# A change to a kernel

A Trainium2 kernel in Tile. Each change is traced through the code before it is run; then its result is given, and at the end why.

## The kernel

This version passes the check below.

~~~python
from contextlib import ExitStack
import concourse.bass as bass
import concourse.tile as tile
from concourse import mybir
from concourse.masks import make_identity
from concourse._compat import with_exitstack
F32 = mybir.dt.float32
I32 = mybir.dt.int32
AF = mybir.ActivationFunctionType
ALU = mybir.AluOpType
AX = mybir.AxisListType
ET = mybir.EngineType
PSUM = bass.MemoryType.PSUM
EPS = 1e-5
HEADS = 16
DH = 64
BIG = 3.0e38
@with_exitstack
def kernel_body(
    ctx: ExitStack,
    tc: tile.TileContext,
    x: bass.AP,
    lat_ctx: bass.AP,
    g_xattn: bass.AP,
    g_ffn: bass.AP,
    ln_m_g: bass.AP,
    ln_m_b: bass.AP,
    ln_l_g: bass.AP,
    ln_l_b: bass.AP,
    wq: bass.AP,
    wkv: bass.AP,
    wout: bass.AP,
    gate_w: bass.AP,
    w1: bass.AP,
    b1: bass.AP,
    w2: bass.AP,
    b2: bass.AP,
    out: bass.AP,
):
    nc = tc.nc
    P = 128
    B, S, D = x.shape
    SC = lat_ctx.shape[1]
    INNER = wq.shape[1]
    E, _, FF = w1.shape
    KD = D // P
    NF = FF // P
    NP = HEADS // 2
    CC = 3
    CP = SC // CC
    NK = SC + S
    T = B * S
    CAP = T
    PADS = E * CAP
    NSLOT = 2 * T // P + E - 1
    C = D + 4
    RG = 4
    chunks = [(c * CP, CP) for c in range(CC)] + [(SC, S)]
    NCK = 4
    KC = (NK + NCK - 1) // NCK
    NKP = NCK * KC
    keys = [(c * KC, min(KC, NK - c * KC)) for c in range(NCK)]
    NG = NP // 2
    outf = out.rearrange("b s d -> (b s) d")
    const = ctx.enter_context(tc.tile_pool(name="const", bufs=1))
    dram = ctx.enter_context(tc.tile_pool(name="dram", bufs=1, space=bass.MemoryType.DRAM))
    acc = dram.tile([T + P, D], F32, name="acc")
    xg = dram.tile([E * CAP + P, C], F32, name="xg")
    b1d = dram.tile([E, P, NF], F32, name="b1d")
    ident = const.tile([P, P], F32, name="ident")
    make_identity(nc, ident)
    nhalf = const.tile([P, 4], F32, name="nhalf")
    nc.gpsimd.memset(nhalf, -0.5)
    rank = const.tile([P, E], F32, name="rank")
    for e in range(E):
        nc.gpsimd.memset(rank[:, e : e + 1], float(E - e))
    eoff = const.tile([P, E], F32, name="eoff")
    for e in range(E):
        nc.gpsimd.memset(eoff[:, e : e + 1], float(e * CAP))
    ones = const.tile([P, P], F32, name="ones")
    nc.gpsimd.memset(ones, 1.0)
    before = const.tile([P, P], F32, name="before")
    nc.gpsimd.memset(before, 1.0)
    nc.gpsimd.affine_select(
        out=before,
        in_=before,
        pattern=[[1, P]],
        compare_op=ALU.is_gt,
        fill=0.0,
        base=0,
        channel_multiplier=-1,
    )
    tok = const.tile([S, B], I32, name="tok")
    nc.gpsimd.iota(tok, pattern=[[S, B]], base=0, channel_multiplier=1)
    pad = const.tile([P, C], F32, name="pad")
    nc.gpsimd.memset(pad, 0.0)
    nc.gpsimd.iota(
        pad[:, D + 1 : D + 2].bitcast(I32), pattern=[[0, 1]], base=T, channel_multiplier=1
    )
    lg = const.tile([S, B, E], F32, name="lg")
    macc = const.tile([S, E], F32, name="macc")
    nc.gpsimd.memset(macc, 0.0)
    tg = const.tile([P, 2], F32, name="tg")
    nc.sync.dma_start(tg[:, 0:1], g_xattn.partition_broadcast(P))
    nc.sync.dma_start(tg[:, 1:2], g_ffn.partition_broadcast(P))
    nc.scalar.activation(tg, tg, AF.Tanh)
    lnrows = const.tile([4 * KD, P], F32, name="lnrows")
    for n, v in enumerate((ln_m_g, ln_m_b, ln_l_g, ln_l_b)):
        nc.sync.dma_start(lnrows[n * KD : (n + 1) * KD, :], v.rearrange("(k p) -> k p", p=P))
    b1rows = const.tile([E * NF, P], F32, name="b1rows")
    gw_sb = const.tile([P, KD, E], F32, name="gw_sb")
    lnT = const.tile([P, 4 * KD], F32, name="lnT")
    b1T = const.tile([P, E * NF], F32, name="b1T")
    def fill(n):
        q = CAP // P
        rows = xg[n * CAP : (n + 1) * CAP, :].rearrange("(q p) c -> p q c", p=P)
        nc.sync.dma_start(rows, pad.unsqueeze(1).to_broadcast([P, q, C]))
    with ExitStack() as at:
        wp = at.enter_context(tc.tile_pool(name="wattn", bufs=1))
        io = at.enter_context(tc.tile_pool(name="io", bufs=3))
        small = at.enter_context(tc.tile_pool(name="small", bufs=3))
        proj = at.enter_context(tc.tile_pool(name="proj", bufs=2))
        rows = at.enter_context(tc.tile_pool(name="rows", bufs=2))
        rt = at.enter_context(tc.tile_pool(name="rt", bufs=2))
        soft = at.enter_context(tc.tile_pool(name="soft", bufs=2))
        ps_m = at.enter_context(tc.tile_pool(name="ps_m", bufs=4, space=PSUM))
        ps_s = at.enter_context(tc.tile_pool(name="ps_s", bufs=2, space=PSUM))
        wq_sb = wp.tile([P, KD, INNER], F32, name="wq_sb")
        wkv_sb = wp.tile([P, KD, 2 * INNER], F32, name="wkv_sb")
        wo_sb = wp.tile([P, NP, D], F32, name="wo_sb")
        xin, cin = {}, {}
        kvT, qT, kT, vv = {}, {}, {}, {}
        outT, lat = {}, {}
        def load(b):
            xin[b] = io.tile([S, 1, D], F32, tag="xin", name=f"xin_{b}", bufs=6)
            nc.sync.dma_start(xin[b][:, 0, :], x[b])
            cin[b] = io.tile([CP, CC, D], F32, tag="cin", name=f"cin_{b}")
            nc.sync.dma_start(cin[b], lat_ctx[b].rearrange("(p c) d -> p c d", c=CC))
        def stat(st, mv, c, src):
            nc.vector.bn_stats(st[:, c, :], src)
            nc.vector.bn_aggr(mv[:, c, :], st[:, c, :])
        def ln_parts(b):
            st = small.tile([CP, CC + 1, 6], F32, tag="stc", name=f"stc_{b}")
            mv = small.tile([CP, CC + 1, 2], F32, tag="mvc", name=f"mvc_{b}")
            rs = small.tile([CP, CC + 2], F32, tag="rsc", name=f"rsc_{b}")
            def latents():
                stat(st[:S], mv[:S], CC, xin[b][:, 0, :])
                gp = nc.gpsimd
                ve = small.tile([CP, CC + 2], F32, tag="vec", name=f"vec_{b}")
                gp.tensor_scalar(ve[:, :CC], mv[:, :CC, 1], EPS, None, ALU.add)
                gp.tensor_tensor(rs[:, :CC], ve[:, :CC], nhalf[:CP, :CC], ALU.pow)
                v, r = mv[:S, CC, 1:2], rs[:S, CC : CC + 1]
                e1, e2 = ve[:S, CC : CC + 1], ve[:S, CC + 1 :]
                gp.tensor_scalar(e1, v, EPS, None, ALU.add)
                gp.tensor_tensor(r, e1, nhalf[:S, :1], ALU.pow)
                gp.tensor_tensor(e2, v, r, ALU.mult)
                gp.tensor_tensor(e2, e2, r, ALU.mult)
                gp.tensor_scalar(e2, e2, EPS, None, ALU.add)
                gp.tensor_tensor(e1, e2, nhalf[:S, :1], ALU.pow)
                gp.tensor_tensor(rs[:S, CC + 1 :], r, e1, ALU.mult)
            def apply(dst, src, rows, c, r):
                nc.vector.tensor_scalar(
                    dst, src, mv[:rows, c, 0:1], rs[:rows, r : r + 1], ALU.subtract, ALU.mult
                )
            def latents_apply():
                lat[b] = io.tile([S, 1, D], F32, tag="lat", name=f"lat_{b}", bufs=2)
                apply(lat[b][:, 0, :], xin[b][:, 0, :], S, CC, CC + 1)
            first = [lambda c=c: stat(st, mv, c, cin[b][:, c, :]) for c in range(CC)]
            then = [
                lambda c=c: apply(cin[b][:, c, :], cin[b][:, c, :], CP, c, c) for c in range(CC)
            ]
            return first + [latents], then + [latents_apply]
        def turn(b, k):
            if b % 2 == 0 and k == 0:
                kvT[b // 2] = proj.tile([P, KD, 2, NK], F32, tag="kvT", name=f"kvT_{b}")
            ps = ps_m.tile([P, 512], F32, tag="m", name=f"ps_turn_{b}_{k}")
            for c, (o, n) in enumerate(chunks):
                src = cin[b][:, c, :] if c < CC else lat[b][:, 0, :]
                nc.tensor.transpose(
                    ps[:, o : o + n], src[:, k * P : (k + 1) * P], ident[:n, :n]
                )
            dst = kvT[b // 2][:, k, b % 2, :]
            for lo, hi, v in ((0, SC, 0), (SC, NK, 2)):
                nc.scalar.activation(
                    dst[:, lo:hi],
                    ps[:, lo:hi],
                    AF.Identity,
                    bias=lnT[:, (v + 1) * KD + k : (v + 1) * KD + k + 1],
                    scale=lnT[:, v * KD + k : v * KD + k + 1],
                )
        def q_unit(g, i):
            if i == 0:
                qT[g] = proj.tile([P, NP, 2, S], F32, tag="qT", name=f"qT_{g}")
            ps = ps_m.tile([P, 2, S], F32, tag="m", name=f"ps_q_{g}_{i}")
            for k in range(KD):
                nc.tensor.matmul(
                    ps,
                    lhsT=wq_sb[:, k, i * P : (i + 1) * P],
                    rhs=kvT[g][:, k, :, SC:NK],
                    start=(k == 0),
                    stop=(k == KD - 1),
                )
            nc.scalar.mul(qT[g][:, i], ps, DH**-0.5)
        def k_unit(b, i):
            ps = ps_m.tile([P, 512], F32, tag="m", name=f"ps_k_{b}_{i}")
            for k in range(KD):
                nc.tensor.matmul(
                    ps[:, :NK],
                    lhsT=wkv_sb[:, k, i * P : (i + 1) * P],
                    rhs=kvT[b // 2][:, k, b % 2, :],
                    start=(k == 0),
                    stop=(k == KD - 1),
                )
            kT[b, i] = proj.tile([P, NK], F32, tag="kT", name=f"kT_{b}_{i}", bufs=9)
            nc.scalar.copy(kT[b, i], ps[:, :NK])
        def v_unit(b, h, c):
            if c == 0:
                vv[b, h] = proj.tile([KC, NCK, 512], F32, tag="vv", name=f"vv_{b}_{h}")
            o, n = keys[c]
            ps = ps_m.tile([P, 512], F32, tag="m", name=f"ps_v_{b}_{h}_{c}")
            for k in range(KD):
                nc.tensor.matmul(
                    ps[:n],
                    lhsT=kvT[b // 2][:, k, b % 2, o : o + n],
                    rhs=wkv_sb[:, k, INNER + h * 512 : INNER + (h + 1) * 512],
                    start=(k == 0),
                    stop=(k == KD - 1),
                )
            nc.scalar.copy(vv[b, h][:n, c, :], ps[:n])
        pss, nmx, ex, sm, exT = {}, {}, {}, {}, {}
        def scores(n):
            b, s = divmod(n, NG)
            for i in (2 * s, 2 * s + 1):
                ps = ps_s.tile([S, 2, 512], F32, tag="s", name=f"ps_s_{b}_{i}")
                for j in range(2):
                    r = slice(j * DH, (j + 1) * DH)
                    nc.tensor.matmul(
                        ps[:, j, :NK],
                        lhsT=qT[b // 2][r, i, b % 2, :],
                        rhs=kT[b, i][r, :],
                        start=True,
                        stop=True,
                    )
                pss[b, i] = ps
            for i in (2 * s, 2 * s + 1):
                nmx[b, i] = soft.tile([S, 2], F32, tag="nmx", name=f"nmx_{b}_{i}", bufs=4)
                nc.vector.tensor_reduce(
                    nmx[b, i], pss[b, i][:, :, :NK], AX.X, ALU.max, negate=True
                )
        def exps(n, p):
            b, s = divmod(n, NG)
            i = 2 * s + p
            ps = pss.pop((b, i))
            t = soft.tile([S, 2, NKP], F32, tag="ex", name=f"ex_{b}_{i}", bufs=4)
            nc.gpsimd.memset(t[:, :, NK:], 0.0)
            sm[b, i] = soft.tile([S, 2], F32, tag="sm", name=f"sm_{b}_{i}", bufs=4)
            for j in range(2):
                nc.scalar.activation(
                    t[:, j, :NK],
                    ps[:, j, :NK],
                    AF.Exp,
                    bias=nmx[b, i][:, j : j + 1],
                    accum_out=sm[b, i][:, j : j + 1],
                )
            ex[b, i] = t
        def norm(n, p):
            b, s = divmod(n, NG)
            i = 2 * s + p
            rc = soft.tile([S, 2], F32, tag="rc", name=f"rc_{b}_{i}", bufs=4)
            nc.vector.reciprocal(rc, sm.pop((b, i)))
            for j in range(2):
                nc.vector.tensor_scalar_mul(
                    ex[b, i][:, j, :NK], ex[b, i][:, j, :NK], rc[:, j : j + 1]
                )
        def turn_attn(n, h):
            b, s = divmod(n, NG)
            i, j = 2 * s + h // 2, h % 2
            ps = ps_m.tile([KC, NCK, S], F32, tag="m", name=f"ps_t_{b}_{i}_{j}")
            for c in range(NCK):
                nc.tensor.transpose(
                    ps[:, c, :], ex[b, i][:, j, c * KC : (c + 1) * KC], ident[:S, :S]
                )
            exT[b, i, j] = soft.tile([KC, NCK, S], F32, tag="exT", name=f"exT_{b}_{i}_{j}", bufs=6)
            nc.vector.tensor_copy(exT[b, i, j], ps)
        def attend(n):
            b, s = divmod(n, NG)
            if s == 0:
                outT[b] = soft.tile([P, NP, S], F32, tag="outT", name=f"outT_{b}")
            ps = ps_m.tile([P, 2, S], F32, tag="m", name=f"ps_o_{b}_{s}")
            for p in range(2):
                i = 2 * s + p
                for c, (_, m) in enumerate(keys):
                    for j in range(2):
                        h = 2 * i + j
                        nc.tensor.matmul(
                            ps[j * DH : (j + 1) * DH, p, :],
                            lhsT=vv[b, h // 8][:m, c, (h % 8) * DH : (h % 8 + 1) * DH],
                            rhs=exT[b, i, j][:m, c, :],
                            start=(c == 0),
                            stop=(c == NCK - 1),
                        )
            nc.scalar.copy(outT[b][:, 2 * s : 2 * s + 2, :], ps)
        xr, sel, topv = {}, {}, {}
        ps_p, rsx, mvx, x1, ps_xn, xT = {}, {}, {}, {}, {}, {}
        def project(b):
            g, j = divmod(b, RG)
            if j == 0:
                xr[g] = rows.tile([S, RG, 2, C], F32, tag="xr", name=f"xr_{g}")
                nc.gpsimd.memset(xr[g][:, :, :, D + 2 :], 0.0)
            ps_p[b] = ps_m.tile([S, D], F32, tag="m", name=f"ps_p_{b}")
            for i in range(NP):
                nc.tensor.matmul(
                    ps_p[b],
                    lhsT=outT[b][:, i, :],
                    rhs=wo_sb[:, i, :],
                    start=(i == 0),
                    stop=(i == NP - 1),
                )
        def residual(b):
            x1[b] = io.tile([S, D], F32, tag="x1", name=f"x1_{b}", bufs=2)
            nc.vector.scalar_tensor_tensor(
                x1[b], ps_p.pop(b), tg[:S, 0:1], xin[b][:, 0, :], ALU.mult, ALU.add
            )
            nc.sync.dma_start(acc[b * S : (b + 1) * S, :], x1[b])
            st = small.tile([S, 1, 6], F32, tag="stx", name=f"stx_{b}")
            mvx[b] = small.tile([S, 1, 2], F32, tag="mvx", name=f"mvx_{b}")
            stat(st, mvx[b], 0, x1[b])
            ve = small.tile([S, 1], F32, tag="vex", name=f"vex_{b}")
            nc.gpsimd.tensor_scalar(ve, mvx[b][:, 0, 1:2], EPS, None, ALU.add)
            rsx[b] = small.tile([S, 1], F32, tag="rsx", name=f"rsx_{b}")
            nc.gpsimd.tensor_tensor(rsx[b], ve, nhalf[:S, :1], ALU.pow)
        def normed(b):
            g, j = divmod(b, RG)
            nc.vector.tensor_scalar(
                xr[g][:, j, 0, :D], x1[b], mvx[b][:, 0, 0:1], rsx[b], ALU.subtract, ALU.mult
            )
            nc.gpsimd.tensor_copy(xr[g][:, j, 1, :D], xr[g][:, j, 0, :D])
        def turn_normed(b):
            g, j = divmod(b, RG)
            ps_xn[b] = ps_m.tile([P, KD, S], F32, tag="m", name=f"ps_xn_{b}")
            for k in range(KD):
                nc.tensor.transpose(
                    ps_xn[b][:, k, :], xr[g][:, j, 0, k * P : (k + 1) * P], ident[:S, :S]
                )
        def normed_out(b):
            xT[b] = io.tile([P, KD, S], F32, tag="xT", name=f"xT_{b}", bufs=2)
            nc.vector.tensor_copy(xT[b], ps_xn.pop(b))
        ps_lg = {}
        def logits_of(b):
            ps_lg[b] = ps_m.tile([S, E], F32, tag="m", name=f"ps_lg_{b}")
            for k in range(KD):
                nc.tensor.matmul(
                    ps_lg[b],
                    lhsT=xT[b][:, k, :],
                    rhs=gw_sb[:, k, :],
                    start=(k == 0),
                    stop=(k == KD - 1),
                )
        def logits_out(b):
            nc.vector.tensor_copy(lg[:, b, :], ps_lg.pop(b))
        def over_e(v):
            return v.unsqueeze(2).to_broadcast([S, RG, E])
        def over_b(v):
            return v.unsqueeze(1).to_broadcast([S, RG, E])
        def first_largest(src, n, g):
            mx = rt.tile([S, RG], F32, tag=f"mx{n}", name=f"mx{n}_{g}")
            nc.vector.tensor_reduce(mx, src, AX.X, ALU.max)
            at = rt.tile([S, RG, E], F32, tag=f"sel{n}", name=f"sel{n}_{g}")
            nc.vector.tensor_tensor(at, src, over_e(mx), ALU.is_equal)
            nc.vector.tensor_tensor(at, at, over_b(rank[:S]), ALU.mult)
            top = rt.tile([S, RG], F32, tag=f"top{n}", name=f"top{n}_{g}")
            nc.vector.tensor_reduce(top, at, AX.X, ALU.max)
            nc.vector.tensor_tensor(at, at, over_e(top), ALU.is_equal)
            return mx, at
        def route_parts(g):
            logits = lg[:, g * RG : (g + 1) * RG, :]
            v = {}
            def new(tag, shape, dtype=F32):
                v[tag] = rt.tile(shape, dtype, tag=tag, name=f"{tag}_{g}")
                return v[tag]
            def first_choice():
                v["m1"], v["s1"] = first_largest(logits, 1, g)
            def second_choice():
                rest = new("rest", [S, RG, E])
                nc.vector.scalar_tensor_tensor(rest, v["s1"], -BIG, logits, ALU.mult, ALU.add)
                v["m2"], v["s2"] = first_largest(rest, 2, g)
                p2 = new("p2", [S, RG])
                nc.vector.tensor_tensor(p2, v["m2"], v["m1"], ALU.subtract)
                nc.scalar.activation(p2, p2, AF.Exp)
            def counts():
                both = new("both", [S, RG, E])
                nc.vector.tensor_tensor(both, v["s1"], v["s2"], ALU.add)
                had = new("had", [S, RG, E])
                nc.vector.tensor_copy(had[:, 0, :], macc)
                for j in range(1, RG):
                    nc.vector.tensor_tensor(
                        had[:, j, :], had[:, j - 1, :], both[:, j - 1, :], ALU.add
                    )
                nc.vector.tensor_tensor(macc, had[:, RG - 1, :], both[:, RG - 1, :], ALU.add)
            def places():
                ps = ps_m.tile([S, RG, E], F32, tag="m", name=f"ps_pos_{g}")
                v["ps"] = ps
                nc.tensor.matmul(
                    ps, lhsT=before[:S, :S], rhs=v["both"], start=True, stop=False
                )
                nc.tensor.matmul(ps, lhsT=ones[:S, :S], rhs=v["had"], start=False, stop=True)
            def gates():
                den = new("den", [S, RG])
                nc.vector.tensor_scalar(den, v["p2"], 1.0, None, ALU.add)
                c1 = new("c1", [S, RG])
                nc.vector.reciprocal(c1, den)
                nc.vector.tensor_scalar(xr[g][:, :, 0, D], c1, tg[:S, 1:2], None, ALU.mult)
                nc.vector.tensor_tensor(
                    xr[g][:, :, 1, D], xr[g][:, :, 0, D], v["p2"], ALU.mult
                )
                for k in range(2):
                    nc.gpsimd.tensor_copy(
                        xr[g][:, :, k, D + 1].bitcast(I32), tok[:, g * RG : (g + 1) * RG]
                    )
            def slots_of():
                place = new("place", [S, RG, E])
                nc.vector.tensor_tensor(place, v["ps"], over_b(eoff[:S]), ALU.add)
                slot = new("slot", [S, 2, RG])
                for k, s in enumerate((v["s1"], v["s2"])):
                    nc.vector.tensor_tensor(s, s, place, ALU.mult)
                    nc.vector.tensor_reduce(slot[:, k, :], s, AX.X, ALU.add)
                sloti = new("sloti", [S, 2, RG], I32)
                nc.vector.tensor_copy(sloti, slot)
                for j in range(RG):
                    for k in range(2):
                        nc.gpsimd.indirect_dma_start(
                            out=xg[:, :],
                            out_offset=bass.IndirectOffsetOnAxis(
                                ap=sloti[:, k, j : j + 1], axis=0
                            ),
                            in_=xr[g][:, j, k, :],
                            in_offset=None,
                        )
            return first_choice, second_choice, counts, places, gates, slots_of
        load(0)
        nc.scalar.dma_start(wq_sb, wq.rearrange("(k p) f -> p k f", p=P))
        load(1)
        for v in range(2):
            nc.scalar.dma_start(
                wkv_sb[:, :, v * INNER : (v + 1) * INNER],
                wkv[:, v * INNER : (v + 1) * INNER].rearrange("(k p) f -> p k f", p=P),
            )
        load(2)
        nc.sync.dma_start(xg[PADS : PADS + P, :], pad)
        nc.sync.dma_start(wo_sb, wout.rearrange("(c p) d -> p c d", p=P))
        nc.sync.dma_start(b1rows, b1.rearrange("e (c p) -> (e c) p", p=P))
        nc.sync.dma_start(gw_sb, gate_w.rearrange("(k p) e -> p k e", p=P))
        ps = ps_m.tile([P, 4 * KD], F32, tag="m", name="ps_ln")
        nc.tensor.transpose(ps, lnrows, ident[: 4 * KD, : 4 * KD])
        nc.vector.tensor_copy(lnT, ps)
        def ln(b):
            for parts in ln_parts(b):
                for part in parts:
                    part()
        for b in range(2):
            ln(b)
            for k in range(KD):
                turn(b, k)
        for i in range(2):
            q_unit(0, i)
            k_unit(0, i)
        scores(0)
        exps(0, 0)
        for i in range(2, 4):
            q_unit(0, i)
            k_unit(0, i)
        exps(0, 1)
        ln(2)
        for c in range(NCK):
            v_unit(0, 0, c)
        norm(0, 0)
        norm(0, 1)
        load(3)
        for i in range(4, 6):
            q_unit(0, i)
        for k in range(KD):
            turn(2, k)
        ps = ps_m.tile([P, E * NF], F32, tag="m", name="ps_b1")
        nc.tensor.transpose(ps, b1rows, ident[: E * NF, : E * NF])
        nc.vector.tensor_copy(b1T, ps)
        nc.sync.dma_start(
            b1d.rearrange("e p c -> p e c"), b1T.rearrange("p (e c) -> p e c", e=E)
        )
        ln_now, ln_then = ln_parts(3)
        for part in ln_now + ln_then:
            part()
        LAST = B * NG
        order = ExitStack()
        order.enter_context(tc.manual_schedule(engines={ET.PE, ET.DVE, ET.Activation, ET.SP}))
        fills = {1: 3, 2: 3, 3: 2}
        filled = 0
        for n in range(LAST):
            b, s = divmod(n, NG)
            if s == 0:
                if b + 4 < B:
                    load(b + 4)
                for _ in range(fills.get(b, 0)):
                    fill(filled)
                    filled += 1
            kb, ks = divmod(n + 2, NG)
            ku = [lambda i=2 * ks + p: k_unit(kb, i) for p in range(2)] if kb < B else []
            if s < 2:
                vu = [lambda c=2 * s + p: v_unit(b, 1, c) for p in range(2)]
            elif b + 1 < B:
                vu = [lambda c=2 * (s - 2) + p: v_unit(b + 1, 0, c) for p in range(2)]
            else:
                vu = []
            g, i = divmod(n + 6, 2 * NG)
            qu = [lambda: q_unit(g, i)] if g < B // 2 else []
            pe = [[], [], [], [], []]
            dve = [[], [], [], []]
            if b % 2 == 1 and s in (1, 2) and b + 3 < B:
                if s == 1:
                    ln_now, ln_then = ln_parts(b + 3)
                for h in range(4):
                    dve[h].append(ln_now[h] if s == 1 else ln_then[h])
            if b % 2 == 1 and s == 3:
                if b + 3 < B:
                    pe[1] += [lambda k=k: turn(b + 3, k) for k in range(KD)]
                if b + 4 < B:
                    ln_now, ln_then = ln_parts(b + 4)
                    for h in range(4):
                        dve[h].append(ln_now[h])
            if b % 2 == 0 and b > 0 and s == 0 and b + 3 < B:
                for h in range(4):
                    dve[h].append(ln_then[h])
            if b % 2 == 0 and s == 1 and b + 3 < B:
                pe[1] += [lambda k=k: turn(b + 3, k) for k in range(KD)]
            if b > 0 and s == 0:
                pe[3].append(lambda: project(b - 1))
                dve[3].append(lambda: residual(b - 1))
            if b > 0 and s == 1:
                dve[0].append(lambda: normed(b - 1))
                pe[2].append(lambda: turn_normed(b - 1))
                dve[2].append(lambda: normed_out(b - 1))
                pe[4].append(lambda: logits_of(b - 1))
            if b > 0 and s == 2:
                dve[0].append(lambda: logits_out(b - 1))
                if b % RG == 0:
                    r = route_parts(b // RG - 1)
                    for h in range(3):
                        dve[h + 1].append(r[h])
            if b > 0 and s == 3 and b % RG == 0:
                pe[0].append(r[3])
                dve[0].append(r[4])
                dve[1].append(r[5])
            if n > 0:
                attend(n - 1)
            more = n + 1 < LAST
            if more:
                scores(n + 1)
                exps(n + 1, 0)
            slots = [vu[:1], qu, ku[:1], vu[1:], ku[1:]]
            for h in range(5):
                for unit in slots[h] + pe[h]:
                    unit()
                if h == 4:
                    break
                turn_attn(n, h)
                for part in dve[h]:
                    part()
                if more and h == 0:
                    exps(n + 1, 1)
                if more and h in (1, 3):
                    norm(n + 1, h // 2)
        attend(LAST - 1)
        order.close()
        b = B - 1
        for part in (project, residual, normed, turn_normed, normed_out, logits_of, logits_out):
            part(b)
        for part in route_parts(B // RG - 1):
            part()
    wpool = ctx.enter_context(tc.tile_pool(name="wexp", bufs=2))
    tiles = ctx.enter_context(tc.tile_pool(name="tiles", bufs=2))
    mp = ctx.enter_context(tc.tile_pool(name="map", bufs=1))
    ps_h = ctx.enter_context(tc.tile_pool(name="ps_h", bufs=4, space=PSUM))
    ps_y = ctx.enter_context(tc.tile_pool(name="ps_y", bufs=2, space=PSUM))
    ps_r = ctx.enter_context(tc.tile_pool(name="ps_r", bufs=2, space=PSUM))
    ps = ps_r.tile([P, E], F32, tag="r", name="ps_count")
    nc.tensor.matmul(ps, lhsT=ones[:S, :], rhs=macc, start=True, stop=True)
    whole = mp.tile([P, E], I32, name="whole")
    nc.vector.tensor_scalar(whole, ps, float(P - 1), None, ALU.add)
    nc.vector.tensor_single_scalar(whole, whole, -P, op=ALU.bitwise_and)
    size = mp.tile([P, E], F32, name="size")
    nc.vector.tensor_copy(size, whole)
    first = mp.tile([P, E + 1], F32, name="first")
    nc.vector.memset(first[:, 0:1], 0.0)
    for e in range(E):
        nc.vector.tensor_tensor(
            first[:, e + 1 : e + 2], first[:, e : e + 1], size[:, e : e + 1], ALU.add
        )
    row = mp.tile([P, 1], F32, name="row")
    nc.gpsimd.iota(
        row, pattern=[[0, 1]], base=0, channel_multiplier=P, allow_small_or_imprecise_dtypes=True
    )
    begun = mp.tile([P, E], F32, name="begun")
    nc.vector.tensor_scalar(begun, first[:, :E], row, None, ALU.is_le)
    where = mp.tile([P, 2], F32, name="where")
    nc.vector.tensor_reduce(where[:, 0:1], begun, AX.X, ALU.add)
    nc.vector.tensor_scalar(where[:, 0:1], where[:, 0:1], -1.0, None, ALU.add)
    nc.vector.tensor_tensor(begun, begun, first[:, :E], ALU.mult)
    base = mp.tile([P, 1], F32, name="base")
    nc.vector.tensor_reduce(base, begun, AX.X, ALU.max)
    nc.vector.tensor_tensor(base, row, base, ALU.subtract)
    nc.vector.scalar_tensor_tensor(
        where[:, 1:2], where[:, 0:1], float(CAP), base, ALU.mult, ALU.add
    )
    used = mp.tile([P, 1], F32, name="used")
    nc.vector.tensor_tensor(used, row, first[:, E : E + 1], ALU.is_lt)
    nc.vector.tensor_scalar(where[:, 1:2], where[:, 1:2], float(-PADS), None, ALU.add)
    nc.vector.tensor_scalar(
        where[:, 1:2], where[:, 1:2], used, float(PADS), ALU.mult, ALU.add
    )
    wherei = mp.tile([P, 2], I32, name="wherei")
    nc.vector.tensor_copy(wherei, where)
    got = {}
    def fetch(t):
        safe = "both are made above from counts that add up to 2 * T"
        e = nc.values_load(
            wherei[t : t + 1, 0:1],
            engines=[ET.SP],
            min_val=0,
            max_val=E - 1,
            skip_runtime_bounds_check_because=safe,
        )
        r = nc.values_load(
            wherei[t : t + 1, 1:2],
            engines=[ET.SP],
            min_val=0,
            max_val=PADS,
            skip_runtime_bounds_check_because=safe,
        )
        xs = tiles.tile([P, C], F32, tag="xs", name=f"xs_{t}", bufs=4)
        nc.sync.dma_start(xs, xg[bass.ds(r, P), :])
        w1t = wpool.tile([P, KD, FF], F32, tag="w1", name=f"w1_{t}")
        nc.sync.dma_start(w1t, w1[bass.ds(e, 1)].rearrange("o (k p) f -> p (o k) f", p=P))
        b1t = wpool.tile([P, NF], F32, tag="b1", name=f"b1_{t}", bufs=3)
        nc.sync.dma_start(b1t, b1d[bass.ds(e, 1)].rearrange("o p c -> p (o c)"))
        w2t = wpool.tile([P, NF, D], F32, tag="w2", name=f"w2_{t}")
        nc.sync.dma_start(w2t, w2[bass.ds(e, 1)].rearrange("o (c p) d -> p (o c) d", p=P))
        b2t = wpool.tile([P, D], F32, tag="b2", name=f"b2_{t}", bufs=3)
        nc.sync.dma_start(b2t, b2[bass.ds(e, 1), :].to_broadcast([P, D]))
        got[t] = (xs, w1t, b1t, w2t, b2t)
    def turn_rows(t):
        xs = got[t][0]
        ps = ps_r.tile([P, KD, P], F32, tag="r", name=f"ps_x_{t}")
        for k in range(KD):
            nc.tensor.transpose(ps[:, k, :], xs[:, k * P : (k + 1) * P], ident)
        xsT = tiles.tile([P, KD, P], F32, tag="xsT", name=f"xsT_{t}")
        nc.vector.tensor_copy(xsT, ps)
        return xsT
    def hidden(t, xsT):
        _, w1t, b1t, _, _ = got[t]
        h = tiles.tile([P, NF, P], F32, tag="h", name=f"h_{t}")
        for f in range(NF):
            ps = ps_h.tile([P, P], F32, tag="h", name=f"ps_h_{t}_{f}")
            for k in range(KD):
                nc.tensor.matmul(
                    ps,
                    lhsT=w1t[:, k, f * P : (f + 1) * P],
                    rhs=xsT[:, k, :],
                    start=(k == 0),
                    stop=(k == KD - 1),
                )
            nc.scalar.activation(h[:, f, :], ps, AF.Gelu, bias=b1t[:, f : f + 1])
        return h
    def combine(t, h):
        xs, _, _, w2t, b2t = got.pop(t)
        ps = ps_y.tile([P, D], F32, tag="y", name=f"ps_y_{t}")
        for f in range(NF):
            nc.tensor.matmul(
                ps, lhsT=h[:, f, :], rhs=w2t[:, f, :], start=(f == 0), stop=(f == NF - 1)
            )
        y = tiles.tile([P, D], F32, tag="y", name=f"y_{t}")
        nc.vector.tensor_tensor(y, ps, b2t, ALU.add)
        nc.vector.tensor_scalar(y, y, xs[:, D : D + 1], None, ALU.mult)
        nc.gpsimd.indirect_dma_start(
            out=acc[:, :],
            out_offset=bass.IndirectOffsetOnAxis(ap=xs[:, D + 1 : D + 2].bitcast(I32), axis=0),
            in_=y,
            in_offset=None,
            compute_op=ALU.add,
        )
    fetch(0)
    fetch(1)
    xsT = turn_rows(0)
    pending = None
    for t in range(NSLOT):
        h = hidden(t, xsT)
        if t + 1 < NSLOT:
            xsT = turn_rows(t + 1)
        if pending is not None:
            combine(*pending)
        pending = (t, h)
        if t + 2 < NSLOT:
            fetch(t + 2)
    combine(*pending)
    half = T // 2
    for n, eng in enumerate((nc.sync, nc.scalar)):
        eng.dma_start(
            outf[n * half : (n + 1) * half, :].rearrange("(p q) d -> p (q d)", p=P),
            acc[n * half : (n + 1) * half, :].rearrange("(p q) d -> p (q d)", p=P),
        )
_INS = [
    "x", "ctx_1024", "g_xattn", "g_ffn",
    "L0_xattn_ln_m_g", "L0_xattn_ln_m_b", "L0_xattn_ln_l_g", "L0_xattn_ln_l_b",
    "L0_xattn_Wq", "L0_xattn_Wkv", "L0_xattn_Wout",
    "L0_ffn_gate_w", "L0_ffn_w1", "L0_ffn_b1", "L0_ffn_w2", "L0_ffn_b2",
]
_OUTS = [((32, 112, 256), "float32")]
def kernel(**inputs):
    import numpy as _np
    import concourse.bacc as _bacc
    import concourse.tile as _tile
    from concourse import mybir as _mybir
    from concourse.bass_utils import run_bass_kernel_spmd as _run
    nc = _bacc.Bacc("TRN2", target_bir_lowering=False, num_devices=1)
    arrays, args = {}, []
    for name in _INS:
        a = _np.ascontiguousarray(inputs[name])
        arrays[f"in_{name}_dram"] = a
        args.append(nc.dram_tensor(f"in_{name}_dram", a.shape, _mybir.dt.from_np(a.dtype), kind="ExternalInput").ap())
    for i, (shape, dtype) in enumerate(_OUTS):
        dt = _mybir.dt.from_np(_np.dtype(dtype))
        args.append(nc.dram_tensor(f"out_{i}_dram", shape, dt, kind="ExternalOutput").ap())
    with _tile.TileContext(nc) as tc:
        kernel_body(tc, *args)
    r = _run(nc, [arrays], core_ids=[0])
    got = tuple(r.results[0][f"out_{i}_dram"] for i in range(len(_OUTS)))
    return got[0]
~~~

## The check

Each version is built for the chip and then run in the instruction-level simulator with its race detector on. The run must end, and the outputs must be finite and agree with the reference within bounds. A version can fail by a data race, a semaphore race, a deadlock, NaN or inf, wrong values, a read of memory that it has not written, or a refusal by the build. The simulator fills memory that was never written with NaN and refuses most reads of bytes that still belong to an earlier tile. Tile gives a tile its slot at its first write; tiles of one tag take their slots in the order in which the code first writes them, while other ready work may be reordered; a deadlock over slots is found when the kernel is built.

## Change 1, to the kernel above

~~~diff
--- before.py
+++ after.py
@@ -101,12 +101,7 @@
     macc = const.tile([S, E], F32, name="macc")
     nc.gpsimd.memset(macc, 0.0)
     tg = const.tile([P, 2], F32, name="tg")
-    nc.sync.dma_start(tg[:, 0:1], g_xattn.partition_broadcast(P))
-    nc.sync.dma_start(tg[:, 1:2], g_ffn.partition_broadcast(P))
-    nc.scalar.activation(tg, tg, AF.Tanh)
     lnrows = const.tile([4 * KD, P], F32, name="lnrows")
-    for n, v in enumerate((ln_m_g, ln_m_b, ln_l_g, ln_l_b)):
-        nc.sync.dma_start(lnrows[n * KD : (n + 1) * KD, :], v.rearrange("(k p) -> k p", p=P))
     b1rows = const.tile([E * NF, P], F32, name="b1rows")
     gw_sb = const.tile([P, KD, E], F32, name="gw_sb")
     lnT = const.tile([P, 4 * KD], F32, name="lnT")
@@ -135,36 +130,32 @@
             xin[b] = io.tile([S, 1, D], F32, tag="xin", name=f"xin_{b}", bufs=6)
             nc.sync.dma_start(xin[b][:, 0, :], x[b])
             cin[b] = io.tile([CP, CC, D], F32, tag="cin", name=f"cin_{b}")
-            nc.sync.dma_start(cin[b], lat_ctx[b].rearrange("(p c) d -> p c d", c=CC))
+            rows = lat_ctx[b].rearrange("(p c) d -> p c d", c=CC)
+            for lo, hi in ((0, S), (S, CP)):
+                nc.sync.dma_start(cin[b][lo:hi], rows[lo:hi])
         def stat(st, mv, c, src):
             nc.vector.bn_stats(st[:, c, :], src)
             nc.vector.bn_aggr(mv[:, c, :], st[:, c, :])
         def ln_parts(b):
             st = small.tile([CP, CC + 1, 6], F32, tag="stc", name=f"stc_{b}")
             mv = small.tile([CP, CC + 1, 2], F32, tag="mvc", name=f"mvc_{b}")
-            rs = small.tile([CP, CC + 2], F32, tag="rsc", name=f"rsc_{b}")
+            rs = small.tile([CP, CC + 1], F32, tag="rsc", name=f"rsc_{b}")
             def latents():
                 stat(st[:S], mv[:S], CC, xin[b][:, 0, :])
                 gp = nc.gpsimd
-                ve = small.tile([CP, CC + 2], F32, tag="vec", name=f"vec_{b}")
+                ve = small.tile([CP, CC + 1], F32, tag="vec", name=f"vec_{b}")
                 gp.tensor_scalar(ve[:, :CC], mv[:, :CC, 1], EPS, None, ALU.add)
                 gp.tensor_tensor(rs[:, :CC], ve[:, :CC], nhalf[:CP, :CC], ALU.pow)
-                v, r = mv[:S, CC, 1:2], rs[:S, CC : CC + 1]
-                e1, e2 = ve[:S, CC : CC + 1], ve[:S, CC + 1 :]
-                gp.tensor_scalar(e1, v, EPS, None, ALU.add)
-                gp.tensor_tensor(r, e1, nhalf[:S, :1], ALU.pow)
-                gp.tensor_tensor(e2, v, r, ALU.mult)
-                gp.tensor_tensor(e2, e2, r, ALU.mult)
-                gp.tensor_scalar(e2, e2, EPS, None, ALU.add)
-                gp.tensor_tensor(e1, e2, nhalf[:S, :1], ALU.pow)
-                gp.tensor_tensor(rs[:S, CC + 1 :], r, e1, ALU.mult)
+                v, e = mv[:S, CC, 1:2], ve[:S, CC:]
+                gp.tensor_scalar(e, v, 1.0 + EPS, EPS * EPS, ALU.mult, ALU.add)
+                gp.tensor_tensor(rs[:S, CC:], e, nhalf[:S, :1], ALU.pow)
             def apply(dst, src, rows, c, r):
                 nc.vector.tensor_scalar(
                     dst, src, mv[:rows, c, 0:1], rs[:rows, r : r + 1], ALU.subtract, ALU.mult
                 )
             def latents_apply():
                 lat[b] = io.tile([S, 1, D], F32, tag="lat", name=f"lat_{b}", bufs=2)
-                apply(lat[b][:, 0, :], xin[b][:, 0, :], S, CC, CC + 1)
+                apply(lat[b][:, 0, :], xin[b][:, 0, :], S, CC, CC)
             first = [lambda c=c: stat(st, mv, c, cin[b][:, c, :]) for c in range(CC)]
             then = [
                 lambda c=c: apply(cin[b][:, c, :], cin[b][:, c, :], CP, c, c) for c in range(CC)
@@ -437,61 +428,78 @@
                             in_offset=None,
                         )
             return first_choice, second_choice, counts, places, gates, slots_of
+        order = ExitStack()
+        order.enter_context(tc.manual_schedule(engines={ET.PE, ET.DVE, ET.Activation, ET.SP}))
         load(0)
-        nc.scalar.dma_start(wq_sb, wq.rearrange("(k p) f -> p k f", p=P))
+        for n, v in enumerate((ln_m_g, ln_m_b, ln_l_g, ln_l_b)):
+            nc.scalar.dma_start(
+                lnrows[n * KD : (n + 1) * KD, :], v.rearrange("(k p) -> k p", p=P)
+            )
+        def weights(eng, dst, src, lo, hi):
+            eng.dma_start(dst[:, :, lo:hi], src[:, lo:hi].rearrange("(k p) f -> p k f", p=P))
+        weights(nc.scalar, wkv_sb, wkv, 0, 2 * P)
         load(1)
-        for v in range(2):
-            nc.scalar.dma_start(
-                wkv_sb[:, :, v * INNER : (v + 1) * INNER],
-                wkv[:, v * INNER : (v + 1) * INNER].rearrange("(k p) f -> p k f", p=P),
-            )
+        weights(nc.scalar, wq_sb, wq, 0, 2 * P)
+        weights(nc.sync, wkv_sb, wkv, 2 * P, INNER)
+        weights(nc.sync, wq_sb, wq, 2 * P, INNER)
+        weights(nc.sync, wkv_sb, wkv, INNER, INNER + 512)
         load(2)
-        nc.sync.dma_start(xg[PADS : PADS + P, :], pad)
+        weights(nc.sync, wkv_sb, wkv, INNER + 512, 2 * INNER)
+        load(3)
+        nc.sync.dma_start(tg[:, 0:1], g_xattn.partition_broadcast(P))
+        nc.sync.dma_start(tg[:, 1:2], g_ffn.partition_broadcast(P))
         nc.sync.dma_start(wo_sb, wout.rearrange("(c p) d -> p c d", p=P))
         nc.sync.dma_start(b1rows, b1.rearrange("e (c p) -> (e c) p", p=P))
         nc.sync.dma_start(gw_sb, gate_w.rearrange("(k p) e -> p k e", p=P))
+        nc.sync.dma_start(xg[PADS : PADS + P, :], pad)
+        (f0, t0), (f1, t1), (f2, t2) = (ln_parts(b) for b in range(3))
+        def do(parts):
+            for part in parts:
+                part()
         ps = ps_m.tile([P, 4 * KD], F32, tag="m", name="ps_ln")
         nc.tensor.transpose(ps, lnrows, ident[: 4 * KD, : 4 * KD])
+        do(f0)
         nc.vector.tensor_copy(lnT, ps)
-        def ln(b):
-            for parts in ln_parts(b):
-                for part in parts:
-                    part()
-        for b in range(2):
-            ln(b)
-            for k in range(KD):
-                turn(b, k)
+        do(f1[:1])
+        do(t0)
+        for k in range(KD):
+            turn(0, k)
+        for i in range(2):
+            k_unit(0, i)
+        do(f1[1:])
+        do(t1)
+        for k in range(KD):
+            turn(1, k)
         for i in range(2):
             q_unit(0, i)
-            k_unit(0, i)
         scores(0)
         exps(0, 0)
-        for i in range(2, 4):
-            q_unit(0, i)
-            k_unit(0, i)
+        q_unit(0, 2)
+        k_unit(0, 2)
+        do(f2)
         exps(0, 1)
-        ln(2)
-        for c in range(NCK):
-            v_unit(0, 0, c)
+        q_unit(0, 3)
+        k_unit(0, 3)
         norm(0, 0)
+        do(t2)
+        v_unit(0, 0, 0)
+        v_unit(0, 0, 1)
         norm(0, 1)
-        load(3)
-        for i in range(4, 6):
-            q_unit(0, i)
+        v_unit(0, 0, 2)
+        q_unit(0, 4)
+        v_unit(0, 0, 3)
+        q_unit(0, 5)
         for k in range(KD):
             turn(2, k)
-        ps = ps_m.tile([P, E * NF], F32, tag="m", name="ps_b1")
-        nc.tensor.transpose(ps, b1rows, ident[: E * NF, : E * NF])
-        nc.vector.tensor_copy(b1T, ps)
-        nc.sync.dma_start(
-            b1d.rearrange("e p c -> p e c"), b1T.rearrange("p (e c) -> p e c", e=E)
-        )
+        def b1_turned():
+            ps = ps_m.tile([P, E * NF], F32, tag="m", name="ps_b1")
+            nc.tensor.transpose(ps, b1rows, ident[: E * NF, : E * NF])
+            nc.vector.tensor_copy(b1T, ps)
+            nc.sync.dma_start(
+                b1d.rearrange("e p c -> p e c"), b1T.rearrange("p (e c) -> p e c", e=E)
+            )
         ln_now, ln_then = ln_parts(3)
-        for part in ln_now + ln_then:
-            part()
         LAST = B * NG
-        order = ExitStack()
-        order.enter_context(tc.manual_schedule(engines={ET.PE, ET.DVE, ET.Activation, ET.SP}))
         fills = {1: 3, 2: 3, 3: 2}
         filled = 0
         for n in range(LAST):
@@ -526,10 +534,16 @@
                     ln_now, ln_then = ln_parts(b + 4)
                     for h in range(4):
                         dve[h].append(ln_now[h])
-            if b % 2 == 0 and b > 0 and s == 0 and b + 3 < B:
+            if b % 2 == 0 and s == 0 and b + 3 < B:
+                for h in range(4):
+                    dve[h] += [ln_then[h]] if b > 0 else [ln_now[h]]
+            if b == 0 and s == 1:
                 for h in range(4):
                     dve[h].append(ln_then[h])
-            if b % 2 == 0 and s == 1 and b + 3 < B:
+                nc.scalar.activation(tg, tg, AF.Tanh)
+            if b == 0 and s == 3:
+                dve[2].append(b1_turned)
+            if b % 2 == 0 and s == (1 if b > 0 else 2) and b + 3 < B:
                 pe[1] += [lambda k=k: turn(b + 3, k) for k in range(KD)]
             if b > 0 and s == 0:
                 pe[3].append(lambda: project(b - 1))
~~~

### Trace

Step 1. The hunks in order.
- Hunk 1 takes the loads of `tg` and `lnrows` and the `AF.Tanh` out of the head; the const tiles stay.
- Hunk 2 splits the `cin` load at partition S, narrows `rsc` and `vec` from CC + 2 to CC + 1 columns, and replaces seven GpSimd operations with a closed form.
- Hunk 3 opens `manual_schedule` before `load(0)`, cuts the weight loads into column ranges, moves `load(3)` ahead of all compute, reorders the prologue, wraps the b1 transpose in `b1_turned`, and stops running batch 3's layer norm there.
- Hunk 4 runs batch 3's `ln_now` at n = 0, its `ln_then` and the Tanh at n = 1, and `b1_turned` at n = 3. `turn(3, k)` moves from s = 1 to s = 2.

Step 2. The constants. HEADS = 16 gives NP = 8 and NG = 4; x is 32 x 112 x 256, so B = 32, S = 112, KD = 2. SC is not printed. `mv[:S]` on a CP-row tile implies CP at least 112, and the transposes imply CP at most 128.

Step 3. Does the closed form agree? With r = (v+e)^-1/2, the old code formed r * (v r^2 + e)^-1/2. The product of the two bases is (v+e)(v/(v+e) + e) = v + e v + e^2 = v(1+e) + e^2. The new `gp.tensor_scalar(e, v, 1.0 + EPS, EPS * EPS, ALU.mult, ALU.add)` is that, followed by the same pow. `rs[:S, CC:]` is one column, column CC, and `latents_apply` now passes r = CC. Write and read match.

Step 4. Does the local `rows` in `load` hide the pool `rows`? The assignment is local to `load`; `project` still closes over the pool. The ranges (0, S) and (S, CP) cover each row once. Closed.

Step 5. Could `load(3)` deadlock? `cin` has 3 bufs, so cin_3 takes cin_0's slot, freed by `turn(0, k)`, which is traced later. SP, kept in order, stalls there. Behind it stand `tg`, `wo_sb`, `b1rows`, `gw_sb` and the pad store. `turn(0, k)` needs cin_0 and xin_0, loaded ahead on SP, and `lnT`, whose `lnrows` come through `nc.scalar.dma_start`. `k_unit(0, 0)` and `k_unit(0, 1)` use wkv columns 0 to 255, also on the scalar queue. Nothing that frees cin_0 sits behind the stalled load, so no cycle is visible.

Step 6. Are the weight columns covered? wkv: 0 to 2P, 2P to INNER, INNER to INNER + 512, and from there to 2 * INNER = 2048. wq: 0 to 2P and 2P to INNER. Each column is loaded once and every load is traced before its first consumer. The late `tg` loads precede the Tanh at n = 1, and `residual(0)` first reads `tg` at n = 4.

Step 7. The prologue units. `turn(0, k)` precedes `k_unit(0, 0..1)`, which read only the b % 2 = 0 half of `kvT[0]`. `turn(1, k)` precedes `q_unit(0, 0)`, which reads both halves through `rhs=kvT[g][:, k, :, SC:NK]`. Units q 0 to 5, k 0 to 3 and v (0,0) chunks 0 to 3 are all present, as the loop expects. `turn(2, k)` allocates `kvT[1]` and writes only `kvT[1][:, k, 0, :]`.

Step 8. Who writes the other half, `kvT[1][:, k, 1, :]`, and who reads it first? The only writer is `turn(3, k)`.
- n = 0 (b = 0, s = 0): `dve[h] += ... [ln_now[h]]` runs the statistics. `divmod(6, 8)` gives q_unit(0, 6).
- n = 1: `dve[h].append(ln_then[h])` makes cin_3 normalised and lat_3. `divmod(7, 8)` gives q_unit(0, 7). Previously `turn(3, k)` ran here; now the test `s == (1 if b > 0 else 2)` is false.
- n = 2: the test is true, so `pe[1]` receives `turn(3, 0)` and `turn(3, 1)`. `g, i = divmod(n + 6, 2 * NG)` is divmod(8, 8) = (1, 0), and 1 < 16, so `qu` holds q_unit(1, 0).

Step 9. Which of the two is issued first at n = 2? `slots = [vu[:1], qu, ku[:1], vu[1:], ku[1:]]` puts q_unit(1, 0) in `slots[1]`. The loop is `for unit in slots[h] + pe[h]`, so at h = 1 q_unit(1, 0) comes before turn(3, 0). Its matmuls read `kvT[1][:, k, :, SC:NK]`, both halves, for k = 0 and 1. The second half has not been written. Tracing order defines the dependency: the later writes by `turn(3, k)` become writes after a read, and PE is kept in program order, so no schedule places them first.

Step 10. Could those bytes hold anything useful? `kvT` has bufs=2; `kvT[0]` is still live, so `kvT[1]` is the tag's second slot and is used for the first time. No earlier write to its second half exists. The read is of unwritten SBUF, where the simulator has NaN.

Step 11. Is the steady state affected? For b = 2, `turn(5, k)` runs at s = 1, n = 9, and q_unit(2, 0) at n = 10 (divmod(16, 8)). That order holds, so only the b = 0 exception is broken.

Step 12. The rest, briefly. `b1_turned` at n = 3 takes one `ps_m` tile, frees it by a DVE copy, and stores `b1d` long before `fetch(0)`. `small` has 3 bufs, and stc_3 is first written at n = 0, after batch 0's tiles are done. Neither yields a fault.

Step 13. Weighing. The early read by q_unit(1, 0) is certain on every schedule. It is ordered against the later writes, so it is no race, and no deadlock was found. NaN in `qT[1]` and the scores of batch 3 would be the consequence; the first event is the matmul's read of never-written bytes. The forecast is a failure by an unwritten read, with NaN as the likeliest alternative label.

Verdict before the run: it reads memory that it has not written, or goes out of bounds (chance of passing: 3 in 100).

### Result

The version read memory that it had not written, or went out of bounds.

~~~text
RuntimeError: Attempt to read data for sbuf tensor kvT_2_360 (id: 63) accessed memory that's partially uninitialized
~~~

## Trying a fix

Step 9 found this fault. The tile `kvT_2` is `kvT[1]`, named by `turn(2, 0)`; at n = 2 `q_unit(1, 0)` reads both its halves before `turn(3, k)` fills the second, hence "partially uninitialized". The suffix 360 and id 63 only identify the tile.

~~~diff
--- before.py
+++ after.py
@@ -545,5 +545,5 @@
                 dve[2].append(b1_turned)
             if b % 2 == 0 and s == (1 if b > 0 else 2) and b + 3 < B:
-                pe[1] += [lambda k=k: turn(b + 3, k) for k in range(KD)]
+                pe[1 if b > 0 else 0] += [lambda k=k: turn(b + 3, k) for k in range(KD)]
             if b > 0 and s == 0:
                 pe[3].append(lambda: project(b - 1))
~~~

At n = 2 both `turn(3, k)` now run at h = 0, before `q_unit(1, 0)` at h = 1, and after all four `ln_then` parts of n = 1. Later batches keep their order. Two `ps_m` tiles move earlier, each still freed by activations traced before the next unit, so four slots should suffice. The remaining risk is a fault in the reordered prologue or its queues that the early stop hid. Chance of passing: 88 in 100.

The patched version passed the check.

The run confirms that issuing `turn(3, k)` at h = 0 of n = 2 is enough, and no second fault showed; the patched version was not run on a chip. The patch cures the fault by putting the writer before its reader. It gives up only the place of those two turns after `turn_attn(2, 0)`. Exchanging `qu` with `vu[1:]` in `slots` would be another place to mend: at n = 2 it puts `q_unit(1, 0)` at h = 3, after both turns at h = 1 (not run). The change's other hunks passed only together.

## Why change 1 failed

The deciding rule, from the code and the message, is that the writer of bytes must be traced before their reader; keeping PE in program order only preserves the order as traced.

Before the change, batch 3's layer norm ran whole in the prologue and `turn(3, k)` ran at n = 1, one trip ahead of the reader.

A chip would be harmed too: batch 3's part of that query projection would come from leftover SBUF bytes (not run).

The trace in hindsight. Step 9 decided it; step 8 supplied the sole writer of the half, and step 10 the first use of the slot.

Recounted: divmod(6, 8), divmod(7, 8) and divmod(8, 8) give q_unit(0, 6), (0, 7) and (1, 0); divmod(16, 8) at n = 10 gives (2, 0), after `turn(5, k)` at n = 9.

Step 2 inferred the bounds on CP, since SC is not printed. The message settles that the build got past step 5's slot question; the patched version keeps the prologue and the closed form, and passes.

To carry over. When a producer is moved to a later trip of a hand-ordered loop, compute the trip and the position within it of the first consumer, including a consumer that reads the halves of two batches at once.
